# A change to a kernel

A Trainium2 kernel in raw Bass. Each change is traced through the code before it is run; then its result is given, and at the end why.

## The inputs

From the reference program:

~~~python
kernel_name = 'mk_flamingo_gated_d2_seqx_r4_d90d05'
~~~

The reference program's inputs, by name, type and shape:

~~~text
x: float32 [16, 256, 256]
ctx_1024: float32 [16, 256, 256]
g_xattn: float32 [2]
g_ffn: float32 [2]
L0_xattn_Wq_w: float32 [256, 256]
L0_xattn_Wq_b: float32 [256]
L0_xattn_Wk_w: float32 [256, 256]
L0_xattn_Wk_b: float32 [256]
L0_xattn_Wv_w: float32 [256, 256]
L0_xattn_Wv_b: float32 [256]
L0_xattn_Wo_w: float32 [256, 256]
L0_xattn_Wo_b: float32 [256]
L0_xattn_pos_emb: float32 [16, 64]
L0_ffn_gate_w: float32 [8, 256]
L0_ffn_gate_b: float32 [8]
L0_ffn_w1: float32 [8, 512, 256]
L0_ffn_b1: float32 [8, 512]
L0_ffn_w3: float32 [8, 512, 256]
L0_ffn_b3: float32 [8, 512]
L0_ffn_w2: float32 [8, 256, 256]
L0_ffn_b2: float32 [8, 256]
L0_ffn_sw1: float32 [512, 256]
L0_ffn_sb1: float32 [512]
L0_ffn_sw3: float32 [512, 256]
L0_ffn_sb3: float32 [512]
L0_ffn_sw2: float32 [256, 256]
L0_ffn_sb2: float32 [256]
L1_xattn_w_q: float32 [256, 256]
L1_xattn_b_q: float32 [256]
L1_xattn_w_kv: float32 [256, 512]
L1_xattn_b_kv: float32 [512]
L1_xattn_w_out: float32 [256, 256]
L1_xattn_b_out: float32 [256]
L1_ffn_Wq: float32 [256, 256]
L1_ffn_bq: float32 [256]
L1_ffn_Wk: float32 [256, 256]
L1_ffn_bk: float32 [256]
L1_ffn_Wv: float32 [256, 256]
L1_ffn_bv: float32 [256]
L1_ffn_Wp: float32 [256, 256]
L1_ffn_bp: float32 [256]
L1_ffn_Wr: float32 [15, 256]
L1_ffn_br: float32 [15]
L1_ffn_Ws: float32 [2, 256]
L1_ffn_bs: float32 [2]
L1_ffn_temperature: float32 [16, 1, 1]
L1_ffn_query_embedding: float32 [16, 1, 16]
~~~

## The kernel

This version passes the check below. Parts that the changes do not touch are left out, as marked.

~~~python
from contextlib import ExitStack
import concourse.bass as bass
from concourse import mybir
F32 = mybir.dt.float32
BF16 = mybir.dt.bfloat16
I16 = mybir.dt.int16
U32 = mybir.dt.uint32
ALU = mybir.AluOpType
ACT = mybir.ActivationFunctionType
AX = mybir.AxisListType
P = 128
D = 256
S = 256
B = 16
H = 16
HD = D // H
HB = 2 * HD
HG = P // HD
NC = D // P
NT = S // P
# ... lines 21 to 30 left out
INV_SQRT_HD = HD ** -0.5
TOP = 3
# ... lines 33 to 39 stand in the diff
            "ctxT_psum", "ctxT_ready", "k_psum", "k_ready", "v_psum", "v_ready", "q_psum", "q_ready",
# ... lines 41 to 47 stand in the diff
        + ["cross_" + n for n in LN[1:] + ATT]
        + ["gated_" + n for n in LN[1:] + ATT + ("norm_ready", "rnorm_ready", "q_done", "logits", "glog", "gexp",
# ... lines 50 to 55 left out
class Attention:
    def __init__(self, wq, wk, wv, wo, bq, bk, bv, tbo):
        self.wq, self.wk, self.wv, self.wo = wq, wk, wv, wo
        self.bq, self.bk, self.bv, self.tbo = bq, bk, bv, tbo
# ... lines 60 to 64 left out
    def step(ins):
        count[0] += 1
        ins.then_inc(sem, 1)
        eng.wait_ge(sem, count[0])
    return step
def transpose_weights(nc, k, blocks, small_loads=()):
    sem = k.sem
    with nc.Block() as block:
        @block.sync
        def _(sp):
            for n, (src, _, _) in enumerate(blocks):
                sp.dma_start(k.stage[:, n, :], src).then_inc(sem["loads"], 16)
        @block.tensor
        def _(pe):
            for n in range(len(blocks)):
                if n == 0:
                    pe.wait_ge(sem["loads"], 16 * len(blocks))
                if n >= 8:
                    pe.wait_ge(sem["evacuated"], n - 7)
                for c in range(NC):
                    last = nc.tensor.transpose(k.bank[n % 8][:, c * P:(c + 1) * P],
                                               k.stage[:, n, c * P:(c + 1) * P], k.ident[:])
                last.then_inc(sem["transposed"], 1)
        @block.vector
        def _(dve):
            for n, (_, dst, view) in enumerate(blocks):
                dve.wait_ge(sem["transposed"], n + 1)
                src = k.bank[n % 8][:, 0:D].rearrange("p (c r) -> p c r", c=NC)
                if view == "parity":
                    src = src.rearrange("p c (j t) -> p c t j", t=2)
                if view == "half":
                    nc.vector.tensor_scalar(dst, src, 0.5, None, ALU.mult).then_inc(sem["evacuated"], 1)
                else:
                    nc.vector.tensor_copy(dst, src).then_inc(sem["evacuated"], 1)
    zero(nc, k)
def norm_vector(nc, k, dve, step, n, p):
    sem = k.sem
# ... lines 102 to 104 left out
    nc.vector.tensor_scalar(n.var[:], n.mean_var[:, :, 1], EPS, None, ALU.add).then_inc(sem[p + "var_ready"], 1)
    dve.wait_ge(sem[p + "rstd_ready"], 1)
    for t in range(NT):
        nc.vector.tensor_scalar(n.xn[:, t, :], n.x[:, t, :], n.mean_var[:, t, 0:1], n.rstd[:, t:t + 1],
                                ALU.subtract, ALU.mult).then_inc(sem[p + "xn_ready"], 1)
# ... lines 110 to 113 left out
def transpose_tokens(nc, k, bank, src):
    for c in range(NC):
        for t in range(NT):
            last = nc.tensor.transpose(bank[:, c * S + t * P:c * S + (t + 1) * P],
                                       src[:, t, c * P:(c + 1) * P], k.ident[:])
    return last
def whole(tile):
    return tile[:, :, :].rearrange("p a b -> p (a b)")
def feature_projection(nc, w, src, bank):
    for g in range(NC):
        for c in range(NC):
            last = nc.tensor.matmul(bank[:, g * S:(g + 1) * S], w[:, c, g * P:(g + 1) * P], src[:, c, :],
                                    start=(c == 0), stop=(c == NC - 1))
    return last
def token_projection(nc, w, src, bank):
    for t in range(NT):
        for c in range(NC):
            last = nc.tensor.matmul(bank[:, t * D:(t + 1) * D], src[:, c, t * P:(t + 1) * P], w[:, c, :],
# ... lines 132 to 142 left out
def block_of(h):
    b = h % HG // 2
    return h // HG, slice(HB * b, HB * (b + 1)), h % 2
def scores(nc, h, qT, kT, bank):
    g, r, par = block_of(h)
# ... lines 148 to 153 stand in the diff
    pe.wait_ge(sem["core_loads"], 16 * 2 * NT)
    transpose_tokens(nc, k, k.bank[0], k.core_ctx).then_inc(sem["core_ctxT_psum"], 1)
# ... lines 156 to 188 left out
    for s in range(H + 3):
        if s + 2 < H:
            raw(s + 2)
        for _ in range(PIECES // 2):
            next(side, None)
        h = s - 2
        if 0 <= h < H:
            pe.wait_ge(sem["core_exp"], NT * (h + 1))
# ... lines 197 to 199 left out
        for _ in range(PIECES - PIECES // 2):
            next(side, None)
# ... lines 202 to 214 stand in the diff
    sem = k.sem
    act.wait_ge(sem["core_ctxT_psum"], 1)
    nc.scalar.activation(whole(k.core_ctxT), k.bank[0][:], ACT.Copy).then_inc(sem["core_ctxT_ready"], 1)
# ... lines 218 to 220 left out
    nc.scalar.activation(whole(k.core_norm.xT), k.bank[1][:], ACT.Copy).then_inc(sem["core_xT_ready"], 1)
# ... lines 222 to 224 left out
    nc.scalar.activation(k.core_offset[:], k.bank[1][:, 0:NT * H], ACT.Copy).then_inc(sem["core_offset_ready"], 1)
# ... lines 226 to 243 left out
    for s in range(H + 3):
        if s < H:
# ... lines 246 to 248 left out
            nc.scalar.activation(k.shift16[:], k.shift[:], ACT.Copy).then_inc(sem["core_shift_copied"], 1)
        h = s - 2
        if 0 <= h < H:
# ... lines 252 to 254 left out
            for t in range(NT):
                nc.scalar.activation(k.core_prob[:, t, :], k.z[:, h % 2, t, :], ACT.Exp,
                                     bias=k.negmax[:, h % 2, t:t + 1], scale=INV_SQRT_HD,
                                     accum_out=k.core_sums[:, t, h:h + 1]).then_inc(sem["core_exp"], 1)
        if s + 1 < H:
            gates(s + 1)
        for _ in range(PIECES // 2):
            next(side, None)
        if 0 <= h < H:
            act.wait_ge(sem["core_pT_psum"], h + 1)
            if h >= 2:
                act.wait_ge(sem["core_pv_done"], h - 1)
            nc.scalar.activation(whole(k.core_pT[:, h % 2]), k.bank[2][:], ACT.Copy)\
# ... lines 268 to 273 stand in the diff
                act.wait_ge(sem["core_steps"], 2 * s)
            nc.scalar.activation(whole(k.slope), k.bank[1][:], ACT.Copy).then_inc(sem["core_slope"], 1)
def core_pool(nc, k, pool, side):
    sem = k.sem
# ... lines 278 to 283 left out
    for s in range(H + 3):
        if s < H:
            b = s % 2
            pool.wait_ge(sem["core_shift_copied"], s + 1)
            nc.gpsimd.tensor_tensor(k.minus_u[:], k.shift16[:], k.t_row[:].unsqueeze(1)
                                    .broadcast_to([P, NT, S + 1]), ALU.subtract).then_inc(sem["core_pool_shift"], 1)
# ... lines 290 to 295 left out
        for _ in range(PIECES):
# ... lines 297 to 299 left out
        if s < H:
# ... lines 301 to 303 left out
            nc.gpsimd.tensor_tensor(k.steps[:], k.slope[:], k.rises[:], ALU.mult).then_inc(sem["core_steps"], 1)
            nc.gpsimd.tensor_tensor(k.partial[:], k.slope[:], k.neg_rest[:], ALU.mult).then_inc(sem["core_steps"], 1)
            pool.wait_ge(sem["core_steps"], 2 * s + 2)
            nc.gpsimd.tensor_tensor(k.partial[:], k.partial[:], k.core_scores[:, b], ALU.add)\
                .then_inc(sem["core_partial"], 1)
            pool.wait_ge(sem["core_partial"], s + 1)
def core_vector(nc, k, dve, step, side):
    sem = k.sem
# ... lines 312 to 319 stand in the diff
        dve.wait_ge(sem["core_gates"], h + 1)
        if h >= 1:
            dve.wait_ge(sem["core_pool_shift"], 3 * h - 1)
        step(nc.vector.tensor_tensor_scan(
            k.c[:].rearrange(flat)[:, ::-1], k.gate[:].rearrange(flat)[:, ::-1],
            k.cap[:].rearrange(flat)[:, ::-1], 0.0, ALU.add, ALU.max))
        nc.vector.tensor_scalar(k.low[:], k.c[:, :, 0:S], ROUND, ROUND + 1.0, ALU.add, ALU.subtract)\
# ... lines 327 to 329 left out
    for s in range(H + 3):
        if s < H:
# ... lines 332 to 334 left out
            nc.vector.scalar_tensor_tensor(k.shift[:, :, 0:S], k.diff[:], 1.0, k.low[:], ALU.is_gt,
                                           ALU.add).then_inc(sem["core_shift"], 1)
            dve.wait_ge(sem["core_shift"], s + 1)
            for n, b in enumerate((32, 16, 8, 4, 2, 1)):
# ... lines 339 to 348 left out
        else:
            for _ in range(PIECES - 1):
# ... lines 351 to 355 left out
        if 0 <= h < H:
            dve.wait_ge(sem["core_steps"], 2 * h + 1)
            if h >= 2:
                dve.wait_ge(sem["core_exp"], NT * (h - 1))
            for t in range(NT):
                step(nc.vector.tensor_tensor_scan(k.z[:, h % 2, t, ::-1], k.steps[:, t, ::-1],
                                                  k.steps[:, t, ::-1], 0.0, ALU.add, ALU.bypass))
            dve.wait_ge(sem["core_partial"], h + 1)
            for t in range(NT):
                step(nc.vector.tensor_tensor_reduce(
                    out=k.z[:, h % 2, t, :], in0=k.z[:, h % 2, t, :], in1=k.partial[:, t, :], scale=1.0,
                    scalar=-3e38, op0=ALU.add, op1=ALU.max, accum_out=k.rowmax[:, t:t + 1]))
            nc.vector.tensor_scalar(k.negmax[:, h % 2], k.rowmax[:], -INV_SQRT_HD, None, ALU.mult)\
# ... lines 369 to 388 stand in the diff
    yield
    pe.wait_ge(sem["ffn_xn_ready"], NT)
# ... lines 391 to 400 left out
        for w, bank, signal in ((k.w1, 4, "ffn_h1_done"), (k.w3, 5 + m % 2, "ffn_h3_done")):
# ... lines 402 to 428 left out
        last = nc.tensor.transpose(k.bank[7][0:NE, t * P:(t + 1) * P], k.cw[:, t, :], k.ident[:])
# ... lines 430 to 434 left out
        last = nc.tensor.matmul(k.bank[7][:, t * D:(t + 1) * D], k.cwT[0:NE, t * P:(t + 1) * P],
                                k.b2[0:NE, :], start=True, stop=True)
# ... lines 437 to 451 left out
    yield from attention_tensor(nc, k, pe, "gated")
def side_scalar(nc, k, act):
    sem = k.sem
# ... lines 455 to 463 stand in the diff
    nc.scalar.activation(whole(n.xT), k.bank[4][:], ACT.Copy).then_inc(sem["ffn_xT_ready"], 1)
# ... lines 465 to 480 left out
    for e in range(NE):
        if e >= 1:
            first_linear(2 * e)
            if e == 1:
                act.wait_ge(sem["ffn_cwT_psum"], 1)
                nc.scalar.activation(k.cwT[0:NE, :], k.bank[7][0:NE, 0:S], ACT.Copy)\
# ... lines 487 to 495 left out
    yield from attention_scalar(nc, k, act, "gated")
def side_pool(nc, k, pool):
# ... lines 498 to 502 left out
    for _ in range(2 * NE):
# ... lines 504 to 507 left out
    yield from attention_pool(nc, k, pool, "gated")
# ... lines 509 to 514 stand in the diff
    yield
    norm_vector(nc, k, dve, step, k.norm, "ffn_")
# ... lines 517 to 522 left out
    def hidden(m):
        e, par = divmod(m, 2)
        dve.wait_ge(sem["ffn_h3_done"], m + 1)
        for f in range(2):
            dve.wait_ge(sem["ffn_h1_ready"], 2 * m + f + 1)
            nc.vector.scalar_tensor_tensor(k.u[:, par, f, :], k.bank[5 + m % 2][:, f * S:(f + 1) * S],
                                           k.b3[:, par, f, e:e + 1], k.h1[:, m % 2, f, :],
                                           ALU.add, ALU.mult).then_inc(sem["ffn_u_ready"], 1)
# ... lines 531 to 538 left out
    def linear_part(e):
# ... lines 540 to 545 left out
        nc.vector.scalar_tensor_tensor(k.a[:, e % 2].rearrange(both), k.el, 1.0, k.eg,
                                       ALU.add, ALU.mult).then_inc(sem["ffn_a_ready"], 1)
# ... lines 548 to 567 left out
        last = nc.vector.tensor_tensor(k.cw[:, t, 0:E], k.escore[:, t, :], k.ehot[:], ALU.mult)
# ... lines 569 to 577 left out
    nc.vector.tensor_copy(whole(k.acc), k.bank[7][:]).then_inc(sem["ffn_init"], 1)
# ... lines 579 to 600 left out
def attention_tensor(nc, k, pe, kind):
    sem = k.sem
# ... lines 603 to 609 left out
    src = n.xT if kind == "gated" else k.ctxT
    feature_projection(nc, w.wk, src, k.bank[5]).then_inc(sem[p + "k_psum"], 1)
    yield
    token_projection(nc, w.wv, src, k.bank[6]).then_inc(sem[p + "v_psum"], 1)
    yield
    if kind == "gated":
# ... lines 616 to 618 left out
        transpose_tokens(nc, k, k.bank[4], k.qn).then_inc(sem[p + "qT_psum"], 1)
# ... lines 620 to 625 left out
    pe.wait_ge(sem[p + "v_ready"], 1)
# ... lines 627 to 634 left out
        last = nc.tensor.transpose(maxT[:, t * P:(t + 1) * P],
                                   k.max_parts[:, t].rearrange("p r m h -> p (r m h)"), k.ident16[:])
    last.then_inc(sem[p + "maxT_psum"], 1)
# ... lines 638 to 649 stand in the diff
            pe.wait_ge(sem[p + "pT_ready"], h - 1)
        g, r, par = block_of(h)
        for c in range(NT):
            out = k.bank[6 + h % 2][:, c * S:(c + 1) * S]
            nc.tensor.matmul(out, k.kT[r, par, g, c * P:(c + 1) * P], k.qT[r, g, :], start=True, stop=False)
            last = nc.tensor.matmul(out, k.pick[r, h:h + 1].broadcast_to([HB, P]), k.maxT[r, :],
                                    start=False, stop=True)
        last.then_inc(sem[p + "scoresT"], 1)
        if h >= 1:
            weigh_values(h - 1)
# ... lines 660 to 673 stand in the diff
    yield
    yield
def attention_scalar(nc, k, act, kind):
    sem = k.sem
    p = kind + "_"
    w = k.att[kind]
    act.wait_ge(sem[p + "xT_psum"], 1)
    nc.scalar.activation(whole(k.norm.xT), k.bank[4][:], ACT.Copy).then_inc(sem[p + "xT_ready"], 1)
    yield
    act.wait_ge(sem[p + "k_psum"], 1)
    copy_keys(nc, k, k.bank[5], k.kT, w.bk, sem[p + "k_ready"])
    yield
    yield
    if kind == "gated":
        yield
        act.wait_ge(sem[p + "qT_psum"], 1)
        for g in range(NC):
            nc.scalar.activation(k.qT[:, g, :], k.bank[4][:, g * S:(g + 1) * S], ACT.Copy)\
                .then_inc(sem[p + "q_ready"], 1)
    else:
        act.wait_ge(sem[p + "q_psum"], 1)
        copy_queries(nc, k.bank[7], k.qT, w.bq, sem[p + "q_ready"])
# ... lines 696 to 700 left out
    nc.scalar.activation(k.maxT[:], k.bank[6].bitcast(BF16)[:, 0:S], ACT.Copy)\
        .then_inc(sem[p + "maxT_ready"], 1)
    yield
    for h in range(H):
        act.wait_ge(sem[p + "scoresT"], h + 1)
        if h >= 2:
            act.wait_ge(sem[p + "pv_done"], h - 1)
# ... lines 708 to 716 stand in the diff
    yield
    yield
def attention_pool(nc, k, pool, kind):
    sem = k.sem
    p = kind + "_"
# ... lines 722 to 726 left out
    if kind == "gated":
# ... lines 728 to 730 left out
    for _ in range(2 * H + 1):
        yield
# ... lines 733 to 738 stand in the diff
    w = k.att[kind]
    norm_vector(nc, k, dve, step, k.norm, p)
# ... lines 741 to 749 stand in the diff
        dve.wait_ge(sem[p + "q_psum"], 1)
        q = whole(k.qn)
        heads = k.qn.rearrange("p t (h d) -> p (t h) d", d=HD)
        step(nc.vector.tensor_tensor(k.qn, k.bank[7][:].rearrange("p (t n) -> p t n", t=NT),
                                     w.bq[:].unsqueeze(1).broadcast_to([P, NT, D]), ALU.add))
        step(nc.vector.tensor_tensor(whole(k.qsq), q, q, ALU.mult))
        nc.vector.tensor_reduce(k.sumsq[:], whole(k.qsq).rearrange("p (m d) -> p m d", d=HD),
                                axis=AX.X, op=ALU.add).then_inc(sem[p + "norm_ready"], 1)
        dve.wait_ge(sem[p + "rnorm_ready"], 1)
        step(nc.vector.tensor_tensor(heads, heads, k.rnorm[:].unsqueeze(2).broadcast_to([P, NT * H, HD]),
                                     ALU.mult))
        step(nc.vector.tensor_tensor(k.qn, k.qn, k.qe_row[:].unsqueeze(1).broadcast_to([P, NT, D]), ALU.add))
        nc.vector.tensor_tensor(k.qn.rearrange("p t (h d) -> p t h d", d=HD),
                                k.qn.rearrange("p t (h d) -> p t h d", d=HD),
                                k.temp_row[:].unsqueeze(2).unsqueeze(1).broadcast_to([P, NT, H, HD]),
                                ALU.mult).then_inc(sem[p + "q_done"], 1)
# ... lines 766 to 772 left out
    for t in range(NT):
        negmax = k.row_negmax[:, t, :].unsqueeze(1).broadcast_to([P, P // HB, H])
        step(nc.vector.tensor_copy(k.max_parts[:, t, :, 0, :], negmax))
        last = nc.vector.tensor_tensor(k.max_parts[:, t, :, 1, :], negmax, k.max_parts[:, t, :, 0, :],
                                       ALU.subtract)
        if t < NT - 1:
            step(last)
    last.then_inc(sem[p + "max_ready"], 1)
    yield
# ... lines 782 to 802 stand in the diff
        step(nc.vector.tensor_reduce(k.gmax[:, m, :], k.glog[:, :, a:b], axis=AX.X, op=ALU.max))
    for m, (a, b) in enumerate(parts):
        last = nc.vector.tensor_tensor(k.glog[:, :, a:b], k.glog[:, :, a:b],
                                       k.gmax[:, m, :].unsqueeze(2).broadcast_to([P, NT, b - a]), ALU.subtract)
        if m == 0:
            step(last)
    last.then_inc(sem[p + "glog"], 1)
    yield
    dve.wait_ge(sem[p + "gexp"], 1)
    for m, (a, b) in enumerate(parts):
        step(nc.vector.tensor_reduce(k.gsum[:, m, :], k.gexp[:, :, a:b], axis=AX.X, op=ALU.add))
    step(nc.vector.reciprocal(k.gsum[:], k.gsum[:]))
    for m, (a, b) in enumerate(parts):
        step(nc.vector.tensor_tensor(k.gexp[:, :, a:b], k.gexp[:, :, a:b],
                                     k.gsum[:, m, :].unsqueeze(2).broadcast_to([P, NT, b - a]), ALU.mult))
    for t in range(NT):
        step(nc.vector.max(k.top8[:, t, :], k.gexp[:, t, 0:H - 1]))
    step(nc.vector.tensor_reduce(k.gscale[:, 0, :], k.top8[:, :, 0:TOP], axis=AX.X, op=ALU.add))
    step(nc.vector.tensor_reduce(k.gscale[:, 1, :], k.gexp[:, :, H - 1:NG], axis=AX.X, op=ALU.add))
    step(nc.vector.scalar_tensor_tensor(k.gscale[:, 0, :], k.gscale[:, 0, :], 2.0 * TOP,
                                        k.gexp[:, :, NG - 1], ALU.mult, ALU.mult))
    step(nc.vector.scalar_tensor_tensor(k.gscale[:, 1, :], k.gscale[:, 1, :], 2.0,
                                        k.gexp[:, :, NG - 2], ALU.mult, ALU.mult))
    step(nc.vector.tensor_tensor(k.gscale[:, 0, :], k.gscale[:, 0, :], k.gscale[:, 1, :], ALU.add))
    step(nc.vector.tensor_scalar(k.gscale[:, 0, :], k.gscale[:, 0, :], k.tanh_g[:, 3:4], None, ALU.mult))
    dve.wait_ge(sem[p + "y_done"], 1)
# ... lines 829 to 835 left out
def run_pass(nc, k, core, rest):
    sem = k.sem
    with nc.Block() as block:
        @block.sync
        def _(sp):
            if rest is not None:
                for t in range(NT):
                    sp.dma_start(k.ctx[:, t, :], k.ctx_rows(rest, t)).then_inc(sem["loads"], 16)
                    sp.dma_start(k.norm.x[:, t, :], k.x_rows(rest, t)).then_inc(sem["loads"], 16)
                sp.wait_ge(sem["gated_x_ready"], 1)
                for t in range(NT):
                    sp.dma_start(k.out_rows(rest, t), k.norm.x[:, t, :]).then_inc(sem["stores"], 16)
                sp.wait_ge(sem["stores"], 16 * NT)
        @block.gpsimd
        def _(pool):
            side = side_pool(nc, k, pool) if rest is not None else iter(())
            if core is not None:
                core_pool(nc, k, pool, side)
            for _ in side:
                pass
        @block.tensor
        def _(pe):
            side = side_tensor(nc, k, pe) if rest is not None else iter(())
            if core is not None:
                core_tensor(nc, k, pe, side)
            for _ in side:
                pass
        @block.scalar
        def _(act):
            if core is not None:
                for t in range(NT):
                    act.dma_start(k.core_ctx[:, t, :], k.ctx_rows(core, t)).then_inc(sem["core_loads"], 16)
                    act.dma_start(k.core_norm.x[:, t, :], k.x_rows(core, t)).then_inc(sem["core_loads"], 16)
            side = side_scalar(nc, k, act) if rest is not None else iter(())
            if core is not None:
                core_scalar(nc, k, act, side)
            for _ in side:
                pass
        @block.vector
        def _(dve):
            side = side_vector(nc, k, dve) if rest is not None else iter(())
            if core is not None:
                step = stepper(dve, sem["dve_core"])
                core_vector(nc, k, dve, step, side)
            for _ in side:
                pass
            if core is not None:
                core_tail(nc, k, dve, step)
    zero(nc, k)
def build(nc, x, ctx_in, g_xattn, g_ffn, Wq0, bq0, Wk0, bk0, Wv0, bv0, Wo0, bo0, pos_emb,
# ... lines 886 to 888 left out
    with ExitStack() as ctx:
        k = Kernel()
        k.stack = ctx
        def sb(name, shape, dt=F32):
            return k.stack.enter_context(nc.sbuf_tensor(name, shape, dt))
        k.sem = {name: ctx.enter_context(nc.semaphore(name)) for name in SEMS}
        k.banks = ctx.enter_context(nc.psum_tensor("banks", [P, 8, 512], F32))
        k.bank = [k.banks[:, n, :] for n in range(8)]
# ... lines 897 to 899 left out
        k.wo_cope = sb("wo_cope", [P, NC, D])
# ... lines 901 to 903 left out
        k.wo_cross = sb("wo_cross", [P, NC, D])
# ... lines 905 to 915 left out
        k.wrs = sb("wrs", [P, NC, NG])
# ... lines 917 to 919 left out
        k.bq_cope = sb("bq_cope", [P, NC])
        k.bk_cope = sb("bk_cope", [P, 2, NC])
# ... lines 922 to 930 stand in the diff
        k.bo_gated = sb("bo_gated", [P, D])
        k.qe_row = sb("qe_row", [P, D])
        k.temp_row = sb("temp_row", [P, H])
        k.gate_b = sb("gate_b", [P, E])
        k.brs_row = sb("brs_row", [P, NG])
        k.g_raw = sb("g_raw", [P, 4])
        k.tanh_g = sb("tanh_g", [P, 4])
        k.ident = sb("ident", [P, P])
# ... lines 939 to 945 left out
        preamble = ctx.enter_context(ExitStack())
# ... lines 947 to 949 left out
        k.bias_rows = sb("bias_rows", [NE, 2, 2 * F])
        k.small_rows = sb("small_rows", [32, D])
# ... lines 952 to 963 stand in the diff
        k.x_rows = lambda i, t: x[bass.ds(i, 1), t * P:(t + 1) * P, :].rearrange("a p n -> p (a n)")
        k.ctx_rows = lambda i, t: ctx_in[bass.ds(i, 1), t * P:(t + 1) * P, :].rearrange("a p n -> p (a n)")
        k.out_rows = lambda i, t: out[bass.ds(i, 1), t * P:(t + 1) * P, :].rearrange("a p n -> p (a n)")
        sem = k.sem
        with nc.Block() as block:
            @block.gpsimd
            def _(pool):
                step = stepper(pool, sem["pool_step"])
                exact = dict(channel_multiplier=0, allow_small_or_imprecise_dtypes=True)
                nc.gpsimd.iota(k.cap[:], pattern=[[0, NT], [-1, S + 1]], base=S - NPOS + 1, **exact)\
                    .then_inc(sem["consts"], 1)
                nc.gpsimd.iota(k.t_row32[:], pattern=[[-1, S + 1]], base=S - 1, **exact)
                nc.gpsimd.iota(k.expert_no[:], pattern=[[1, E]], base=0, **exact)
                step(nc.gpsimd.memset(k.ident[:], 0.0))
                nc.gpsimd.affine_select(out=k.ident[:], in_=k.ident[:], compare_op=ALU.not_equal, fill=1.0,
                                        base=0, pattern=[[-1, P]], channel_multiplier=1)\
                    .then_inc(sem["consts"], 1)
                step(nc.gpsimd.memset(k.pick32[:], 0.0))
                for base in range(0, -P, -H):
                    step(nc.gpsimd.affine_select(out=k.pick32[:], in_=k.pick32[:], compare_op=ALU.not_equal,
                                                 fill=1.0, base=base, pattern=[[-1, H]], channel_multiplier=1))
                step(nc.gpsimd.memset(k.heads[:], 1.0))
                step(nc.gpsimd.affine_select(out=k.heads[:], in_=k.heads[:], compare_op=ALU.is_ge, fill=0.0,
                                             base=0, pattern=[[-HD, HG]], channel_multiplier=1))
                nc.gpsimd.affine_select(out=k.heads[:], in_=k.heads[:], compare_op=ALU.is_ge, fill=0.0,
                                        base=HD - 1, pattern=[[HD, HG]], channel_multiplier=-1)\
                    .then_inc(sem["consts"], 1)
            @block.vector
            def _(dve):
                step = stepper(dve, sem["step"])
                dve.wait_ge(sem["consts"], 1)
                step(nc.vector.tensor_scalar(k.cap[:], k.cap[:], TINY, None, ALU.max))
                nc.vector.memset(k.cap[:, :, S:S + 1], TINY)
                nc.vector.memset(k.neghalf[:], -0.5)
                nc.vector.memset(k.half[:], 0.5)
                nc.vector.memset(k.emb[:], 0.0)
                nc.vector.memset(k.small_rows[:], 0.0)
                dve.wait_ge(sem["consts"], 3)
                nc.vector.tensor_copy(k.ident16[:], k.ident[:])
                nc.vector.tensor_copy(k.pick[:], k.pick32[:])
                nc.vector.tensor_copy(k.t_row[:], k.t_row32[:])
                for par in range(2):
                    nc.vector.tensor_reduce(k.parity[:, par:par + 1], k.heads[:, par::2], axis=AX.X, op=ALU.add)
        zero(nc, k)
        def expert_blocks(e, a1, a3, a2, at):
            blocks = []
            for dst, src in ((k.w1, a1), (k.w3, a3)):
                for r in range(2 * F // P):
                    n = P // 2
                    blocks.append((src[r * P:(r + 1) * P, :],
                                   dst[:, at, :, :, r * n:(r + 1) * n].rearrange("p e c t j -> p (e c) t j"),
# ... lines 1015 to 1024 left out
        transpose_weights(nc, k, expert_blocks(E, sw1, sw3, sw2, slice(E, NE)))
        for some in (((k.wq_cope, Wq0), (k.wk_cope, Wk0), (k.wv_cope, Wv0), (k.wo_cope, Wo0)),
                     ((k.wq_gated, Wq2), (k.wk_gated, Wk2), (k.wv_gated, Wv2), (k.wo_gated, Wp2))):
            transpose_weights(nc, k, [(src[r * P:(r + 1) * P, :], dst[:, :, r * P:(r + 1) * P], "plain")
                                      for dst, src in some for r in range(D // P)])
        row = lambda a: a.rearrange("(o n) -> o n", o=1)
        columns = lambda dst, a: [(dst[:, g:g + 1], a[g * P:(g + 1) * P].rearrange("(p o) -> p o", o=1))
                                  for g in range(NC)]
        with nc.Block() as block:
            on_sync = [(k.bias_rows[0:E, 0, :], b1), (k.bias_rows[E:NE, 0, :], row(sb1)),
                       (k.bias_rows[0:E, 1, :], b3), (k.bias_rows[E:NE, 1, :], row(sb3)),
                       (k.b2[0:E, :], b2), (k.b2[E:NE, :], row(sb2)),
# ... lines 1037 to 1054 stand in the diff
                       (k.g_raw[:, 0:2], row(g_xattn).broadcast_to([P, 2])),
                       (k.g_raw[:, 2:4], row(g_ffn).broadcast_to([P, 2]))]
            on_act += [(k.emb[HD * j:HD * (j + 1), 0:NPOS], pos_emb) for j in range(HG)]
            all_loads = 16 * (len(on_sync) + len(on_act))
            @block.sync
            def _(sp):
                for dst, src in on_sync:
                    sp.dma_start(dst, src).then_inc(sem["loads"], 16)
            @block.scalar
            def _(act):
                for dst, src in on_act:
                    act.dma_start(dst, src).then_inc(sem["loads"], 16)
                step = stepper(act, sem["dve_side"])
                act.wait_ge(sem["loads"], all_loads)
                step(nc.scalar.activation(k.tanh_g[:], k.g_raw[:], ACT.Tanh))
# ... lines 1070 to 1075 stand in the diff
                dve.wait_ge(sem["loads"], all_loads)
                nc.vector.scalar_tensor_tensor(k.temp_tmp[:, 0, :], k.temp_row[:], -1.0, k.temp_row[:],
                                               ALU.mult, ALU.max)\
                    .then_inc(sem["consts"], 1)
                for n, dst in enumerate((k.bk_cope, k.bk_cross, k.bk_gated)):
                    for par in range(2):
                        nc.vector.tensor_scalar(dst[:, par, :], k.bk_raw[:, n, :], k.parity[:, par:par + 1],
                                                None, ALU.mult)
                step(nc.vector.tensor_copy(k.emb[:, NPOS:NPOS + 1], k.emb[:, NPOS - 1:NPOS]))
                step(nc.vector.tensor_tensor(k.emb_step[:], k.emb[:, 1:NPOS + 1], k.emb[:, 0:NPOS], ALU.subtract))
                for par in range(2):
                    nc.vector.tensor_scalar(k.table[:, par, :].rearrange("p (r b) -> p r b", b=NPOS),
                                            k.emb_step[:, ::-1].unsqueeze(1).broadcast_to([P, S // NPOS, NPOS]),
                                            k.parity[:, par:par + 1], 1.0 / INV_SQRT_HD, ALU.mult, ALU.mult)
                nc.vector.tensor_scalar(k.first[:], k.heads[:], k.emb[:, 0:1], 1.0 / INV_SQRT_HD,
                                        ALU.mult, ALU.mult)
# ... lines 1092 to 1097 stand in the diff
        with nc.Block() as block:
            @block.tensor
            def _(pe):
                for n in range(2):
                    for par in range(2):
                        for f in range(2):
                            at = (2 * n + par) * 2 + f
                            src = k.bias_rows[:, n, :].rearrange("e (f j t) -> e t f j", f=2, t=2)[:, par, f, :]
                            nc.tensor.transpose(k.bank[0][:, at * 16:at * 16 + NE], src, k.ident[0:NE, 0:NE])
                for c in range(NC):
                    last = nc.tensor.transpose(k.bank[2][:, c * 32:(c + 1) * 32],
                                               k.small_rows[:, c * P:(c + 1) * P], k.ident[0:32, 0:32])
                last.then_inc(sem["transposed"], 1)
            @block.vector
            def _(dve):
                dve.wait_ge(sem["transposed"], 1)
                src = k.bank[0][:, 0:128].rearrange("p (m e) -> p m e", e=16)
                for n, dst in enumerate((k.b1, k.b3)):
                    nc.vector.tensor_copy(dst[:].rearrange("p t f e -> p (t f) e"), src[:, 4 * n:4 * n + 4, 0:NE])
                src = k.bank[2][:, 0:64].rearrange("p (c n) -> p c n", c=NC)
                nc.vector.tensor_copy(k.wgate[:], src[:, :, 0:E])
                nc.vector.tensor_copy(k.wrs[:], src[:, :, E:E + NG])
        zero(nc, k)
        preamble.close()
# ... lines 1122 to 1129 stand in the diff
        k.low = sb("low", [P, NT, S])
        k.diff = sb("diff", [P, NT, S])
# ... lines 1132 to 1145 left out
        k.core_pT = sb("core_pT", [P, 2, NT, S])
        k.core_sums = sb("core_sums", [P, NT, H])
        k.core_rsum = sb("core_rsum", [P, NT, H])
# ... lines 1149 to 1157 left out
        k.core_norm = norm("core_", k.core_pT[:, 0], k.z[:, 1], k.steps)
        k.norm = norm("side_", sb("x", [P, NT, D])[:], sb("xn", [P, NT, D])[:], sb("xT", [P, NC, S])[:])
# ... lines 1160 to 1166 stand in the diff
        k.a = sb("a", [P, 2, 2, S])
        k.cw = sb("cw", [P, NT, NE])
# ... lines 1169 to 1175 left out
        k.glog = sb("glog", [P, NT, NG])
        k.gexp = sb("gexp", [P, NT, NG])
# ... lines 1178 to 1185 left out
        k.etop = sb("etop", [P, NT, 8])
        k.eidx = sb("eidx", [P, NT, 8], U32)
# ... lines 1188 to 1194 stand in the diff
            @block.vector
# ... lines 1196 to 1202 stand in the diff
            run_pass(nc, k, i, i - 1)
        run_pass(nc, k, None, B - 1)
# ... lines 1205 to 1211 left out
def kernel(**inputs):
# ... lines 1213 to 1218 left out
    for name in _INS:
        a = _np.ascontiguousarray(inputs[name])
        arrays[f"in_{name}"] = a
        args.append(nc.dram_tensor(f"in_{name}", a.shape, _mybir.dt.from_np(a.dtype), kind="ExternalInput").ap())
    out = nc.dram_tensor("out_0", (B, S, D), F32, kind="ExternalOutput").ap()
    build(nc, *args, out)
    return _run(nc, [arrays], core_ids=[0]).results[0]["out_0"]
~~~

## The check

Each version is built for the chip and then run in the instruction-level simulator with its race detector on. The run must end, and the outputs must be finite and agree with the reference within bounds. A version can fail by a data race, a semaphore race, a deadlock, NaN or inf, wrong values, a read of memory that it has not written, or a refusal by the build. The simulator fills memory that was never written with NaN and refuses most reads of bytes that still belong to an earlier tile. The race detector takes semaphore waits and drains, with what follows from them, as order. Queue order serves between TensorE's matmuls and transposes, except in the row-tile case below; on another engine it does not order a compute instruction's write after an earlier compute instruction's read, whatever the distance. It also counts as data races, when nothing orders them, two engines on one PSUM bank and 32-partition quadrant, reads included; two matmuls from different row tiles of one tiling mode into one bank and quadrant; and two Pool instructions in which different Q7 cores both read or both write the same 16 partitions, the cores being counted from each operand's start partition. A wait on an engine's compute instruction covers its earlier compute instructions. Most reads of SBUF or PSUM bytes last written under another tensor's name are refused, padding included.

## Change 1, to the kernel above

~~~diff
--- before.py
+++ after.py
@@ -33,7 +33,7 @@
 NG = H + 1
 ATT = ("qT_psum", "kv_src", "k_psum", "k_ready", "v_psum", "v_ready", "q_psum", "q_ready",
        "scores", "max_ready", "maxT_psum", "maxT_ready", "scoresT", "pT_ready", "pv_done",
-       "o_ready", "oT_psum", "oT_ready", "y_done")
+       "oH_ready", "heads_psum", "o_ready", "oT_psum", "oT_ready", "y_done")
 LN = ("loads", "var_ready", "rstd_ready", "xn_ready", "xT_psum", "xT_ready")
 SEMS = (["loads", "stores", "transposed", "evacuated", "consts", "step", "pool_step", "dve_core", "dve_side"]
         + ["core_" + n for n in LN + (
@@ -41,7 +41,7 @@
             "offset_psum", "offset_ready", "scores", "scores_copied", "gates", "low", "diff", "shift", "shift_copied",
             "pool_shift", "table", "moved", "slope", "steps", "partial", "z_ready", "exp", "pT_psum",
             "pT_ready", "pv_done", "o_ready")]
-        + ["tail_" + n for n in ("ctxT_psum", "ctxT_ready", "oT_psum", "oT_ready", "y_done")]
+        + ["tail_" + n for n in ("ctxT_psum", "ctxT_ready", "heads_psum", "o_ready", "oT_psum", "oT_ready", "y_done")]
         + ["ffn_" + n for n in LN[1:] + (
             "logits", "max_ready", "exp", "cw_ready", "cwT_psum", "cwT_ready", "init", "h1_done",
             "h3_done", "h1_ready", "u_ready", "g_ready", "tanh", "a_ready", "y_done", "acc")]
@@ -148,6 +148,18 @@
     for t in range(NT):
         last = nc.tensor.matmul(bank[:, t * S:(t + 1) * S], qT[r, g, t * P:(t + 1) * P], kT[r, par, g, :],
                                 start=True, stop=True)
+    return last
+def out_rows(h):
+    return slice(32 * (h % 4), 32 * (h % 4 + 1)), h // 4
+def weigh(nc, v, width, pT, h, bank, group):
+    rows, _ = out_rows(h)
+    for c in range(NT):
+        last = nc.tensor.matmul(bank[rows, group * S:(group + 1) * S], v[:, c, h * width:h * width + 32],
+                                pT[:, c, :], start=(c == 0), stop=(c == NT - 1), tile_position=(0, 32 * (h % 4)))
+    return last
+def heads_to_tokens(nc, k, t, bank, src):
+    for g in range(H // 4):
+        last = nc.tensor.transpose(bank[:, g * P:(g + 1) * P], src[:, g, t * P:(t + 1) * P], k.ident[:])
     return last
 def core_tensor(nc, k, pe, side):
     sem = k.sem
@@ -202,13 +214,10 @@
         h = s - 3
         if 0 <= h < H:
             pe.wait_ge(sem["core_pT_ready"], h + 1)
-            for t in range(NT):
-                for c in range(NT):
-                    last = nc.tensor.matmul(k.bank[3][:, t * D + h * HD:t * D + (h + 1) * HD],
-                                            k.core_pT[:, h % 2, c, t * P:(t + 1) * P],
-                                            k.core_v[:, c, h * HD:(h + 1) * HD],
-                                            start=(c == 0), stop=(c == NT - 1))
-            last.then_inc(sem["core_pv_done"], 1)
+            group = out_rows(h)[1]
+            if group >= 2 and h % 4 == 0:
+                pe.wait_ge(sem["core_o_ready"], group - 1)
+            weigh(nc, k.core_v, HD, k.core_pT[:, h % 2], h, k.bank[3], group % 2).then_inc(sem["core_pv_done"], 1)
         if s + 1 < H:
             table(s + 1)
 def core_scalar(nc, k, act, side):
@@ -268,6 +277,12 @@
                 .then_inc(sem["core_pT_ready"], 1)
         for _ in range(PIECES - PIECES // 2):
             next(side, None)
+        h = s - 3
+        if h >= 0 and h % 4 == 3:
+            act.wait_ge(sem["core_pv_done"], h + 1)
+            g = h // 4
+            nc.scalar.activation(k.core_oH[:, g, :], k.bank[3][:, g % 2 * S:(g % 2 + 1) * S], ACT.Copy)\
+                .then_inc(sem["core_o_ready"], 1)
         if s < H:
             act.wait_ge(sem["core_moved"], s + 1)
             if s >= 1:
@@ -312,8 +327,7 @@
     dve.wait_ge(sem["core_loads"], 16 * 2 * NT)
     norm_vector(nc, k, dve, step, k.core_norm, "core_")
     dve.wait_ge(sem["core_v_psum"], 1)
-    nc.vector.tensor_tensor(k.core_v[:], k.bank[0][:].rearrange("p (t n) -> p t n", t=NT),
-                            k.bv_cope[:].unsqueeze(1).broadcast_to([P, NT, D]), ALU.add)\
+    nc.vector.tensor_copy(k.core_v[:, :, 0:D], k.bank[0][:].rearrange("p (t n) -> p t n", t=NT))\
         .then_inc(sem["core_v_ready"], 1)
     flat = "p t s -> p (t s)"
     def scan(h):
@@ -369,20 +383,18 @@
                 .then_inc(sem["core_z_ready"], 1)
             dve.wait_ge(sem["core_z_ready"], h + 1)
 def core_tail(nc, k, dve, step):
-    sem = k.sem
-    dve.wait_ge(sem["core_exp"], NT * H)
+    dve.wait_ge(k.sem["core_exp"], NT * H)
     step(nc.vector.reciprocal(k.core_rsum[:], k.core_sums[:]))
-    dve.wait_ge(sem["core_pv_done"], H)
-    step(nc.vector.tensor_tensor(k.core_o[:].rearrange("p t (h d) -> p t h d", d=HD),
-                                 k.bank[3][:].rearrange("p (t h d) -> p t h d", t=NT, h=H),
-                                 k.core_rsum[:].unsqueeze(3).broadcast_to([P, NT, H, HD]), ALU.mult))
 def side_tensor(nc, k, pe):
     sem = k.sem
     n = k.norm
     pe.wait_ge(sem["loads"], 16 * 2 * NT)
     transpose_tokens(nc, k, k.bank[4], k.ctx).then_inc(sem["tail_ctxT_psum"], 1)
-    transpose_tokens(nc, k, k.bank[5], k.core_o).then_inc(sem["tail_oT_psum"], 1)
-    yield
+    for t in range(NT):
+        heads_to_tokens(nc, k, t, k.bank[6 + t], k.core_oH).then_inc(sem["tail_heads_psum"], 1)
+    yield
+    pe.wait_ge(sem["tail_o_ready"], NT)
+    transpose_tokens(nc, k, k.bank[5], k.o).then_inc(sem["tail_oT_psum"], 1)
     pe.wait_ge(sem["tail_oT_ready"], 1)
     token_projection(nc, k.wo_cope, k.oT, k.bank[6]).then_inc(sem["tail_y_done"], 1)
     yield
@@ -455,9 +467,9 @@
     n = k.norm
     act.wait_ge(sem["tail_ctxT_psum"], 1)
     nc.scalar.activation(whole(k.ctxT), k.bank[4][:], ACT.Copy).then_inc(sem["tail_ctxT_ready"], 1)
+    yield
     act.wait_ge(sem["tail_oT_psum"], 1)
     nc.scalar.activation(whole(k.oT), k.bank[5][:], ACT.Copy).then_inc(sem["tail_oT_ready"], 1)
-    yield
     yield
     yield
     act.wait_ge(sem["ffn_xT_psum"], 1)
@@ -509,6 +521,12 @@
 def side_vector(nc, k, dve):
     sem = k.sem
     step = stepper(dve, sem["dve_side"])
+    for t in range(NT):
+        dve.wait_ge(sem["tail_heads_psum"], t + 1)
+        head = k.bank[6 + t][:].rearrange("p (h d) -> p h d", h=H)
+        nc.vector.tensor_tensor(k.o[:, t, :].rearrange("p (h d) -> p h d", d=HD), head[:, :, 0:HD],
+                                k.core_rsum[:, t, :].unsqueeze(2).broadcast_to([P, H, HD]), ALU.mult)\
+            .then_inc(sem["tail_o_ready"], 1)
     yield
     dve.wait_ge(sem["tail_y_done"], 1)
     add_to_x(nc, k, step, k.bank[6], k.tanh_g[:, 0:1], k.bo_cope)
@@ -638,12 +656,9 @@
     yield
     def weigh_values(h):
         pe.wait_ge(sem[p + "pT_ready"], h + 1)
-        for t in range(NT):
-            for c in range(NT):
-                last = nc.tensor.matmul(k.bank[4 + t][:, h * (HD + 1):(h + 1) * (HD + 1)],
-                                        k.pT[:, h % 2, c, t * P:(t + 1) * P], k.v[:, c, h, :],
-                                        start=(c == 0), stop=(c == NT - 1))
-        last.then_inc(sem[p + "pv_done"], 1)
+        group = out_rows(h)[1]
+        weigh(nc, k.v, HD + 1, k.pT[:, h % 2], h, k.bank[4 + group // 2], group % 2)\
+            .then_inc(sem[p + "pv_done"], 1)
     pe.wait_ge(sem[p + "maxT_ready"], 1)
     for h in range(H):
         if h >= 2:
@@ -660,14 +675,17 @@
         yield
     weigh_values(H - 1)
     yield
+    pe.wait_ge(sem[p + "oH_ready"], 2)
+    for t in range(NT):
+        heads_to_tokens(nc, k, t, k.bank[6 + t], k.oH).then_inc(sem[p + "heads_psum"], 1)
+    yield
     pe.wait_ge(sem[p + "o_ready"], NT)
-    pe.wait_ge(sem[p + "pT_ready"], H)
-    transpose_tokens(nc, k, k.bank[6], k.o).then_inc(sem[p + "oT_psum"], 1)
+    transpose_tokens(nc, k, k.bank[4], k.o).then_inc(sem[p + "oT_psum"], 1)
     pe.wait_ge(sem[p + "oT_ready"], 1)
     if kind == "gated":
         for t in range(NT):
             for c in range(NC):
-                last = nc.tensor.matmul(k.bank[4][:, t * NG:(t + 1) * NG], k.oT[:, c, t * P:(t + 1) * P],
+                last = nc.tensor.matmul(k.bank[5][:, t * NG:(t + 1) * NG], k.oT[:, c, t * P:(t + 1) * P],
                                         k.wrs[:, c, :], start=(c == 0), stop=(c == NC - 1))
         last.then_inc(sem[p + "logits"], 1)
     token_projection(nc, w.wo, k.oT, k.bank[7]).then_inc(sem[p + "y_done"], 1)
@@ -708,9 +726,14 @@
         nc.scalar.activation(whole(k.pT[:, h % 2]), k.bank[6 + h % 2][:], ACT.Exp, scale=INV_SQRT_HD)\
             .then_inc(sem[p + "pT_ready"], 1)
         yield
+    for n in range(2):
+        act.wait_ge(sem[p + "pv_done"], (n + 1) * H // 2)
+        nc.scalar.activation(whole(k.oH[:, 2 * n:2 * n + 2]), k.bank[4 + n][:], ACT.Copy)\
+            .then_inc(sem[p + "oH_ready"], 1)
+    yield
     yield
     act.wait_ge(sem[p + "oT_psum"], 1)
-    nc.scalar.activation(whole(k.oT), k.bank[6][:], ACT.Copy).then_inc(sem[p + "oT_ready"], 1)
+    nc.scalar.activation(whole(k.oT), k.bank[4][:], ACT.Copy).then_inc(sem[p + "oT_ready"], 1)
     if kind == "gated":
         act.wait_ge(sem[p + "glog"], 1)
         nc.scalar.activation(whole(k.gexp), whole(k.glog), ACT.Exp).then_inc(sem[p + "gexp"], 1)
@@ -733,6 +756,7 @@
     yield
     yield
     yield
+    yield
 def attention_vector(nc, k, dve, step, kind):
     sem = k.sem
     p = kind + "_"
@@ -741,9 +765,13 @@
     yield
     yield
     dve.wait_ge(sem[p + "v_psum"], 1)
-    nc.vector.tensor_tensor(k.v[:, :, :, 0:HD], k.bank[6][:].rearrange("p (t h d) -> p t h d", t=NT, h=H),
-                            w.bv[:].rearrange("p (h d) -> p h d", h=H).unsqueeze(1)
-                            .broadcast_to([P, NT, H, HD]), ALU.add).then_inc(sem[p + "v_ready"], 1)
+    v = k.bank[6][:].rearrange("p (t h d) -> p t h d", t=NT, h=H)
+    if kind == "gated":
+        last = nc.vector.tensor_tensor(k.v_heads, v, w.bv[:].rearrange("p (h d) -> p h d", h=H).unsqueeze(1)
+                                       .broadcast_to([P, NT, H, HD]), ALU.add)
+    else:
+        last = nc.vector.tensor_copy(k.v_heads, v)
+    last.then_inc(sem[p + "v_ready"], 1)
     yield
     yield
     if kind == "gated":
@@ -782,21 +810,22 @@
     for h in range(H):
         yield
     yield
-    dve.wait_ge(sem[p + "pv_done"], H)
-    for t in range(NT):
-        ov = k.bank[4 + t][:, 0:H * (HD + 1)].rearrange("p (h d) -> p h d", h=H)
+    for t in range(NT):
+        dve.wait_ge(sem[p + "heads_psum"], t + 1)
+        ov = k.bank[6 + t][:].rearrange("p (h d) -> p h d", h=H)
         step(nc.vector.reciprocal(k.rsum[:, t, :], ov[:, :, HD]))
         nc.vector.tensor_tensor(k.o[:, t, :].rearrange("p (h d) -> p h d", d=HD), ov[:, :, 0:HD],
                                 k.rsum[:, t, :].unsqueeze(2).broadcast_to([P, H, HD]), ALU.mult)\
             .then_inc(sem[p + "o_ready"], 1)
+    yield
     if kind == "cross":
-        yield
         dve.wait_ge(sem[p + "y_done"], 1)
         add_to_x(nc, k, step, k.bank[7], k.tanh_g[:, 1:2], w.tbo)
         yield
+        yield
         return
     dve.wait_ge(sem[p + "logits"], 1)
-    step(nc.vector.tensor_tensor(k.glog[:], k.bank[4][:, 0:NT * NG].rearrange("p (t n) -> p t n", t=NT),
+    step(nc.vector.tensor_tensor(k.glog[:], k.bank[5][:, 0:NT * NG].rearrange("p (t n) -> p t n", t=NT),
                                  k.brs_row[:].unsqueeze(1).broadcast_to([P, NT, NG]), ALU.add))
     parts = ((0, H - 1), (H - 1, NG))
     for m, (a, b) in enumerate(parts):
@@ -922,9 +951,7 @@
         k.bq_cross = sb("bq_cross", [P, NC])
         k.bk_cross = sb("bk_cross", [P, 2, NC])
         k.bk_gated = sb("bk_gated", [P, 2, NC])
-        k.bv_cope = sb("bv_cope", [P, D])
         k.bo_cope = sb("bo_cope", [P, D])
-        k.bv_cross = sb("bv_cross", [P, D])
         k.bo_cross = sb("bo_cross", [P, D])
         k.bq_gated = sb("bq_gated", [P, D])
         k.bv_gated = sb("bv_gated", [P, D])
@@ -952,12 +979,13 @@
         k.emb = sb("emb", [P, NPOS + 1])
         k.emb_step = sb("emb_step", [P, NPOS])
         k.bk_raw = sb("bk_raw", [P, 3, NC])
+        k.bv_raw = sb("bv_raw", [P, 2, NC])
         k.heads = sb("heads", [P, HG])
         k.t_row32 = sb("t_row32", [P, S + 1])
         k.pick32 = sb("pick32", [P, H])
         k.att = {
             "cross": Attention(wq=k.wq_cross, wk=k.wk_cross, wv=k.wv_cross, wo=k.wo_cross,
-                               bq=k.bq_cross, bk=k.bk_cross, bv=k.bv_cross, tbo=k.bo_cross),
+                               bq=k.bq_cross, bk=k.bk_cross, bv=None, tbo=k.bo_cross),
             "gated": Attention(wq=k.wq_gated, wk=k.wk_gated, wv=k.wv_gated, wo=k.wo_gated,
                                bq=k.bq_gated, bk=k.bk_gated, bv=k.bv_gated, tbo=k.bo_gated),
         }
@@ -1037,18 +1065,18 @@
                        (k.small_rows[0:E, :], gate_w), (k.small_rows[E:E + H - 1, :], Wr),
                        (k.small_rows[E + H - 1:E + NG, :], Ws)]
             for dst, src in ((k.bq_cope, bq0), (k.bq_cross, bq1), (k.bk_raw[:, 0, :], bk0),
-                             (k.bk_raw[:, 1, :], bkv1[0:D]), (k.bk_raw[:, 2, :], bk2)):
+                             (k.bk_raw[:, 1, :], bkv1[0:D]), (k.bk_raw[:, 2, :], bk2),
+                             (k.bv_raw[:, 0, :], bv0), (k.bv_raw[:, 1, :], bkv1[D:2 * D])):
                 on_sync += columns(dst, src)
             for c in range(NC):
                 r = slice(c * P, (c + 1) * P)
                 on_sync += [(k.wq_cross[:, c, :], wq1[r, :]), (k.wk_cross[:, c, :], wkv1[r, 0:D]),
                             (k.wv_cross[:, c, :], wkv1[r, D:2 * D]), (k.wo_cross[:, c, :], wo1[r, :])]
             on_act = [(dst[:], row(src).broadcast_to([P, src.shape[0]]))
-                      for dst, src in ((k.bv_cope, bv0), (k.bo_cope, bo0), (k.bo_cross, bo1),
+                      for dst, src in ((k.bo_cope, bo0), (k.bo_cross, bo1),
                                        (k.bq_gated, bq2), (k.bv_gated, bv2), (k.bo_gated, bp2),
                                        (k.gate_b, gate_b))]
-            on_act += [(k.bv_cross[:], row(bkv1[D:2 * D]).broadcast_to([P, D])),
-                       (k.qe_row[:], query_emb.rearrange("h o d -> o (h d)").broadcast_to([P, D])),
+            on_act += [(k.qe_row[:], query_emb.rearrange("h o d -> o (h d)").broadcast_to([P, D])),
                        (k.temp_row[:], temperature.rearrange("h a b -> (a b) h").broadcast_to([P, H])),
                        (k.brs_row[:, 0:H - 1], row(br).broadcast_to([P, H - 1])),
                        (k.brs_row[:, H - 1:NG], row(bs).broadcast_to([P, 2])),
@@ -1070,6 +1098,14 @@
                 act.wait_ge(sem["consts"], 1)
                 step(nc.scalar.activation(k.temp_tmp[:, 1, :], k.temp_tmp[:, 0, :], ACT.Exp, scale=-1.0))
                 step(nc.scalar.activation(k.temp_tmp[:, 2, :], k.temp_tmp[:, 1, :], ACT.Ln, bias=1.0))
+            @block.tensor
+            def _(pe):
+                pe.wait_ge(sem["loads"], all_loads)
+                for n, w in enumerate((k.wo_cope, k.wo_cross)):
+                    for c in range(NC):
+                        last = nc.tensor.matmul(k.bank[n][:, 0:D], k.bv_raw[:, n, c:c + 1].broadcast_to([P, P]),
+                                                w[:, c, :], start=(c == 0), stop=(c == NC - 1))
+                last.then_inc(sem["transposed"], 1)
             @block.vector
             def _(dve):
                 step = stepper(dve, sem["step"])
@@ -1092,6 +1128,9 @@
                 dve.wait_ge(sem["dve_side"], 3)
                 step(nc.vector.scalar_tensor_tensor(k.temp_row[:], k.temp_row[:], 0.0, k.temp_tmp[:, 2, :],
                                                     ALU.max, ALU.add))
+                dve.wait_ge(sem["transposed"], 1)
+                for n, b in enumerate((k.bo_cope, k.bo_cross)):
+                    step(nc.vector.tensor_tensor(b[:], b[:], k.bank[n][:, 0:D], ALU.add))
                 for n, b in ((0, k.bo_cope), (1, k.bo_cross), (3, k.bo_gated)):
                     nc.vector.tensor_scalar(b[:], b[:], k.tanh_g[:, n:n + 1], None, ALU.mult)
         zero(nc, k)
@@ -1122,8 +1161,8 @@
         k.stack = ctx
         k.core_qT = sb("core_qT", [P, NC, S])
         k.core_kT = sb("core_kT", [P, 2, NC, S])
-        k.core_v = sb("core_v", [P, NT, D])
-        k.core_o = sb("core_o", [P, NT, D])
+        k.core_v = sb("core_v", [P, NT, D + HD])
+        k.core_oH = sb("core_oH", [P, H // 4, S])
         k.core_offset = sb("core_offset", [P, NT * H])
         k.gate = sb("gate", [P, NT, S + 1])
         k.c = sb("c", [P, NT, S + 1])
@@ -1160,7 +1199,9 @@
         k.ctxT = sb("ctxT", [P, NC, S])
         k.qT = sb("qT", [P, NC, S])
         k.kT = sb("kT", [P, 2, NC, S])
-        k.v = sb("v", [P, NT, H, HD + 1])
+        k.v = sb("v", [P, NT, H * (HD + 1) + HD])
+        v_heads = k.v[:, :, 0:H * (HD + 1)].rearrange("p t (h d) -> p t h d", h=H)
+        k.v_heads = v_heads[:, :, :, 0:HD]
         k.o = sb("o", [P, NT, D])
         k.oT = sb("oT", [P, NC, S])
         k.u = sb("u", [P, 2, 2, S])
@@ -1188,7 +1229,7 @@
         k.eidxf = sb("eidxf", [P, NT, 8])
         k.ehot = sb("ehot", [P, E])
         flat2 = "p t s -> p (t s)"
-        k.ctx, k.qn, k.qsq, k.pT, k.acc = k.u[:, 0], k.u[:, 0], k.u[:, 1], k.a, k.o
+        k.ctx, k.qn, k.qsq, k.pT, k.acc, k.oH = k.u[:, 0], k.u[:, 0], k.u[:, 1], k.a, k.o, k.u[:].rearrange("p a b s -> p (a b) s")
         k.h1 = k.kT
         k.eg, k.el, k.eth = (b.rearrange(flat2) for b in (k.oT[:], k.norm.xn, k.qT[:]))
         with nc.Block() as block:
@@ -1196,7 +1237,9 @@
             def _(dve):
                 nc.vector.memset(k.gate[:, :, S:S + 1], RESET)
                 nc.vector.memset(k.shift[:, :, S:S + 1], 0)
-                nc.vector.memset(k.v[:, :, :, HD:HD + 1], 1.0)
+                nc.vector.memset(v_heads[:, :, :, HD:HD + 1], 1.0)
+                nc.vector.memset(k.v[:, :, H * (HD + 1):], 0.0)
+                nc.vector.memset(k.core_v[:, :, D:], 0.0)
                 nc.vector.memset(k.cw[:, :, E:NE], 1.0)
         run_pass(nc, k, 0, None)
         with nc.Fori(1, B) as i:
~~~

### Trace

1. The diff, in order.
   - Semaphores added: `oH_ready`, `heads_psum` per attention kind; `tail_heads_psum`, `tail_o_ready`.
   - New helpers `out_rows`, `weigh`, `heads_to_tokens`.
   - `core_tensor`: PV now written transposed into bank 3, four heads per 256-column group, two groups alternating.
   - `core_scalar`: evacuates each group to `core_oH`.
   - `core_vector`: V copied without bias; `core_tail` keeps only the reciprocal.
   - `side_tensor`/`side_scalar`/`side_vector`: transposes of `core_oH` into banks 6 and 7, scaling into `k.o`, transpose into bank 5.
   - `attention_*`: PV into banks 4 and 5, `oH` aliasing `k.u`, transposes into 6 and 7, oT in bank 4, logits in bank 5.
   - Preamble: `bv_raw`, a TensorE block folding bv·Wo into `bo`.
   - Allocation: wider `core_v`, `v`; `core_oH`; memsets of the pads.

2. `weigh` shapes. Stationary `v[:, c, h*width : h*width+32]`: K=128, M=32. Moving `pT[:, c, :]` is [128, 256]. The output has 32 rows from 32*(h%4) and 256 columns. `tile_position=(0, 32*(h%4))` matches the output start partition, as the Trainium skill's TensorE page requires for column tiles. For the core, h=15: columns 240..272, and `core_v` has 256+16=272. For the side, h=15: 255..287, and `k.v` has 16*17+16=288. Both fit. All use row group 0 with K=128, so no differing row tiles exist.

3. Written bits. Head h writes quadrant h%4, columns group*256. Its start=True clears the whole bank in that quadrant only. Head 4 in quadrant 0, group 1 clears bits of group 0, which is already completed; data stay. The two c matmuls are consecutive on PE, so no other start falls between them. This closes: the PSUM page says bits, not data, are cleared.

4. Core bank 3 against its reader. Group 0 (h=0..3) at s=3..6; ACT copies after `core_pv_done`>=4, in its iteration s=6. PE writes h=4..7 into columns 256..511 of bank 3 at s=7..10. Does PE at s=7 overlap the ACT copy of group 0? Same bank, same quadrant 0, different columns, and the race detector counts two engines on one bank and quadrant. The printed guard is `if group >= 2 and h % 4 == 0: pe.wait_ge(sem["core_o_ready"], group - 1)`; nothing at group 1. What else orders PE h=4 after ACT's group 0 copy? PE waits `core_pT_ready` >= 5 at s=7. ACT issues `core_pT` of h=4 in its iteration s=6 (h=s-2=4), before the copy of group 0, also in s=6. So pT_ready(h=4) precedes the copy on ACT and does not cover it. Other PE waits before weigh at s=7: `raw(s+2)`=9, side pieces, `core_exp` >= NT*(h+1) with h=s-2=5, that is 12.

5. ACT emits the exps of h=5 in its iteration s=7, after the copy in s=6. In core_tensor the wait `pe.wait_ge(sem["core_exp"], NT * (h + 1))` at s=7 comes before weigh of h=4 at s=7. The rule is that a wait on an engine's compute instruction covers its earlier compute instructions, so exp of h=5 completed covers ACT's group 0 copy. Closed for group 1.
   Group 2 (h=8, s=11): needs ACT's copy of group 1 (ACT s=10); PE at s=11 waits exp of h=9 from ACT s=11. Covered. Group 3 (h=12, s=15): PE waits exp of h=13, ACT s=15, after the group 2 copy at s=14. Covered.
   The explicit waits want `core_o_ready` >= 1 and 2, met by ACT s=6 and s=10. Is PE ahead of ACT in a cycle? The s=6 copy waits `core_pv_done`>=7? It asks h+1 = 4 with h=3, issued by PE at s=6. PE at s=6 needs `core_pT_ready` 4, from ACT s=5. Then ACT s=6 sets `core_pT_ready` 5 before the copy. No cycle visible. After the copy, ACT s=6 takes `core_moved` and slope; PE weigh at s=6 precedes `table(s+1)`. Consistent.

6. Bank 3's former use by other writers. Bank 3's early users in lines 156 to 188 are not printed; the first weigh is at s=3, well after. The old code wrote the same bank from s=3.
   Old `core_pv_done` waits by ACT: `if h >= 2: act.wait_ge(core_pv_done, h-1)`, unchanged, one increment per head: still 16 in total.

7. Last group: h=15 at s=18, ACT s=18 waits 16 and copies `core_oH[:, 3]`. H+3=19 iterations, s up to 18. `core_o_ready` reaches 4.

8. `core_oH` crosses passes: written in pass i, read in the side of pass i+1. Within a pass, side PE reads `core_oH` early while core ACT rewrites it at s=6. Is the read ordered before? Side transposes occur in the first piece of `side_tensor`. Core ACT's copy waits `core_pv_done`>=4, a PE instruction at s=6 after the side's first piece at s=0 if PIECES//2>=1 or the other half. A wait on a PE instruction covers its earlier ones. Closed. `zero(nc, k)` ends each pass after the block.

9. `core_rsum`: written by `core_tail` at pass end, after the side. Side vector reads it in its first piece, the previous pass's value. The next write is later on DVE, through `step`; DVE write after an earlier read on the same engine needs order. `tail_o_ready` increments go to PE, then `tail_y_done` returns, on which `add_to_x` waits. That covers the reads. The old reader in core_tail is gone; the reciprocal's `step` waits for itself. `core_sums` was covered by `core_exp`.

10. Side tail. PE piece 1: ctxT into bank 4, heads into banks 6 and 7, yield. DVE piece 1: waits `tail_heads_psum`, reads bank 6 quadrants while PE writes bank 7, different banks. Writes `k.o`; then yield. PE piece 2: waits `tail_o_ready`>=2, transposes `k.o` into bank 5, then waits `tail_oT_ready`, then writes bank 6. Bank 6 reads by DVE are done. ACT piece 2 waits `tail_oT_psum` and writes `oT`. DVE piece 2 waits `tail_y_done`, from PE piece 2. With DVE and PE in lockstep of core, PE blocking on ACT's piece 2 while ACT is in core work is a matter of piece position: all at the same index. ACT formerly did both in piece 1; yield count is unchanged (moved). PE count: originally the yield followed oT, then y_done, yield; now the same two. DVE adds none. Good.
    `core_oH` columns: partition 32*(h%4)+d, group h//4; transposing gives column g*128+32*(h%4)+d = 32h+d, so the view `(h d)` with h=16, d=32 is right.
    Pad rows d=16..31 are next heads' values and are not read, except d=16 for the side sums, where `HD` column is the ones column. Head 15's pad is zeroed by memset.

11. Is `k.o` free in the side start? `acc` aliases `k.o`, read at the end of the ffn of the previous pass, then gated writes `k.o`; the pass boundary closes that.

12. Attention. PV in banks 4 and 5: heads 0-7 to bank 4, 8-15 to bank 5 (group//2). Bank 4 previously held qT_psum for gated or xT; `copy` of these is waited through `q_ready`, before scores. Bank 5 holds k_psum, waited through `k_ready`. ACT's oH copies come after the head loop: `pv_done`>=8, then 16. Is bank 4 copied while PE writes bank 5? Different banks. ACT's last yield, then the copies' piece: ACT's piece after the h=15 yield, and PE's `weigh_values(15)` piece is after its own h=15 yield too. PE head loop yields 16, then weigh 15, yield, then the piece with `oH_ready`. ACT: 16 yields then copies, yield, yield, oT. PE pieces after loop: A weigh; B heads; C oT. ACT: A oH; B none; C oT. DVE: loop 16 yields then a yield, so its `heads_psum` piece is B if its alignment is one earlier by `max_ready`, then yield, C. Aligned; ACT's exp in the loop sits in the same piece as scoresT.

13. `oH` aliases `k.u`, also `ctx`, `qn`, `qsq`. In cross, `ctx` was transposed to ctxT early, so the loaded data are dead. In gated, `qn` [u[:,0]] was transposed to `qT_psum` by PE, read before ACT's copy. `qsq` is read by DVE's reduce, whose signals reach ACT through norm_ready and q_done. FFN's `u` is read by DVE before; order ffn against gated is by later waits on PE. But which order: side_tensor ends with gated; the tail, ffn, cross (unprinted), gated. In cross, `oH` is read by PE `heads_to_tokens`, then gated's DVE writes `k.qn`, in `k.u`, after waiting `q_psum`, a later PE instruction. Closed. The DVE write after ACT's write is covered likewise.
    `whole(k.oH[:, 2n:2n+2])` yields three dims merged, legal as k.u is contiguous.

14. Heads in banks 6, 7: last scoresT h=14,15 are read by ACT exp; `oH_ready`>=2 on ACT covers them. Bank 7 then gets y by `token_projection` after `oT_ready`, ACT; DVE's read of bank 7 is covered by PE's `o_ready`>=2. oT into bank 4: ACT's oH copy done. Logits bank 5 done. DVE reads logits in bank 5 while PE writes 7: separate.
    maxT's bank 6 is unaffected.

15. `k.o` and `rsum`: `rsum[:, t]` step-waited. In cross, DVE writes `k.o` that PE transposed in the tail; `tail_y_done` covers it.

16. `tail_` and `p` names match the lists. The `ATT` list feeds both kinds.

17. Preamble matmul. `bv_raw[:, n, c:c+1].broadcast_to([P, P])` is a stationary with step 0; `pick` in the passing code has such a stationary too. Out[p, n] = sum over features of bv·wo; the weights `wo_cross` come from loads, `wo_cope` from the earlier block. Softmax weights sum to 1 after normalisation, so adding bv·Wo to bo is exact. `transposed` starts at 0 after `zero`; is there a zero before the next block? The diff's context shows `zero(nc, k)` after this block. The DVE `b[:]` add is via `step`; the following `tensor_scalar` waits on that step. bo load is covered by `all_loads`. Banks 0 and 1: PE writes, DVE reads after the wait. Next block PE writes bank 0 after the block end.
    `step` uses sem `step` with a fresh count; the extra two only extend it.

18. Is `wo_cope` K-layout [P, c, D] with feature on partitions matching `bv_raw` columns (p = feature in chunk c)? `wo_cope` plain transposed blocks: partition = input feature. Matches.

19. Cross DVE yields: before yield, ..., yield; now one extra each kind; pool gains one; ACT one; PE one. DVE cross: yield moved outside, plus an extra yield after. Counts align. Were gated DVE pieces changed? One yield added, aligned with PE C. Piece total rises by two per pass; PIECES is fixed, but `for _ in side: pass` drains leftovers.

20. Leftovers: after the core, draining follows on each engine; DVE drains before core_tail. The new DVE side piece reads the old `core_rsum` early. Fine.

21. SBUF growth: `core_oH` 4*256*4=4096 B replaces `core_o` 2048 B; `core_v` +128 B, `v` +128 B; bv rows removed 2048 B. Net about +256 B; the total cannot be formed. The preamble tensor is freed.

22. Weighing. The riskiest new access is PE's group 1 to 3 writes into bank 3 beside ACT's copy, closed by the `core_exp` wait at the same s. The unseen piece is the PIECES alignment and cross setup. The forecast is a pass.

Verdict before the run: it passes the check (chance of passing: 77 in 100).

### Result

The version passed the check.

## Why change 1 passed

A near version deadlocked:

~~~text
DeadlockException: Deadlock detected!
simulate(): machine quiescent with 45 timeline(s) still parked — deadlock:
  core 0 I-2469: parked on SemWait { wait: SyncWait { sync_type: semaphore, id: 230, ant_name: Some("gated_x_ready"), wait_mode: sem_ge_imm, wait_value: Some(1), wait_reg: None }, receive_overhead_ns: 0 }
  core 0 I-2641: parked on SemWait { wait: SyncWait { sync_type: semaphore, id: 138, ant_name: Some("core_z_ready"), wait_mode: sem_ge_imm, wait_value: Some(10), wait_reg: None }, receive_overhead_ns: 35 }
[cut]
~~~

From that version to this one:

~~~diff
--- before.py
+++ after.py
@@ -818,8 +818,9 @@
                                 k.rsum[:, t, :].unsqueeze(2).broadcast_to([P, H, HD]), ALU.mult)\
             .then_inc(sem[p + "o_ready"], 1)
+    yield
     if kind == "cross":
-        yield
         dve.wait_ge(sem[p + "y_done"], 1)
         add_to_x(nc, k, step, k.bank[7], k.tanh_g[:, 1:2], w.tbo)
+        yield
         yield
         return
~~~

The easiest thing to break is the lockstep of the side generators. Each engine advances its side work by pieces inside its core loop. A side wait may therefore not ask for a signal that another engine issues a piece later, when that engine's core work first needs the blocked engine.

The change gives `attention_tensor` one more piece. `heads_to_tokens` stands alone, then a `yield`, then `o_ready`, `logits` and `y_done`, then two yields: three after the heads piece. DVE must match. The shared `yield` after the `o_ready` loop puts `dve.wait_ge(sem[p + "logits"], 1)` into PE's logits piece. The extra `yield` before `return` gives cross its third.

The near version had no yield between heads and logits in the gated kind, and two instead of three in cross. DVE then entered the work after cross a piece early, and reached gated `logits` two pieces early, since both missing yields count there.

The message fits: one wait stands on `core_z_ready` for 10, which only DVE increments in its core loop, so DVE was likely stuck in side work. The sync queue's `gated_x_ready` wait follows from that. DVE's own entry is cut, so which of the two missing yields bit first is not shown. The rule comes from the code and the message.

Bank 3 is also safe: PE's `core_exp` wait covers ACT's earlier group copy.

On a chip. No chip run of this version is shown, and a pass in the simulator leaves that open.

The trace in hindsight. The forecast was right. Steps 12 and 19 decided it: pieces A, B and C match on PE, ACT and DVE, and DVE's added yields match PE's. Step 22 ranks bank 3 as the riskiest access, while the near run shows the piece alignment as the fragile place. Step 12 left DVE's alignment conditional ("if its alignment is one earlier by `max_ready`"). The printed code has eighteen yields from `max_ready` to DVE's heads wait and eighteen from `maxT_psum` to PE's heads piece, so DVE is at B when those two signals share a piece, not when DVE is one earlier. Steps 8 and 22 rested on `PIECES` and on the cross setup, which are left out. The result settles those doubts for the simulator, and bank 3's order too.

To carry over. When a change adds a stage to one of several generators advanced in lockstep inside core loops, count the yields before and after each cross-engine wait on every engine and in each branch (here cross and gated), including the trailing yields before a return.
